# A change to a kernel

A Trainium2 kernel in raw Bass for eight cores. Each change is traced through the code before it is run; then its result is given, and at the end why.

## The inputs

The reference program's inputs, by name, type and shape, before any split over the cores:

~~~text
x: float32 [16, 128, 256]
ctx_512: float32 [16, 128, 64]
L0_xattn_Wc: float32 [256, 256]
L0_xattn_bc: float32 [256]
L0_ffn_gate_w: float32 [8, 256]
L0_ffn_w1: float32 [8, 256, 176]
L0_ffn_w3: float32 [8, 256, 176]
L0_ffn_w2: float32 [8, 176, 256]
L0_ffn_sw1: float32 [256, 352]
L0_ffn_sw3: float32 [256, 352]
L0_ffn_sw2: float32 [352, 256]
L1_ffn_router_w: float32 [256, 32]
L1_ffn_router_bias: float32 [32]
L1_ffn_w_gate: float32 [32, 256, 128]
L1_ffn_w_up: float32 [32, 256, 128]
L1_ffn_w_down: float32 [32, 128, 256]
L1_ffn_sw_gate: float32 [256, 256]
L1_ffn_sw_up: float32 [256, 256]
L1_ffn_sw_down: float32 [256, 256]
L2_xattn_Wq: float32 [256, 256]
L2_xattn_Wkv_expand: float32 [512, 64]
L2_xattn_Wout: float32 [256, 256]
L2_ffn_w_gate_up: float32 [2048, 256]
L2_ffn_w_proj: float32 [256, 1024]
L3_ffn_gate_w: float32 [8, 256]
L3_ffn_gate_bias: float32 [8]
L3_ffn_shared_gw: float32 [704, 256]
L3_ffn_shared_dw: float32 [256, 352]
L3_ffn_up_w: float32 [8, 352, 256]
L3_ffn_down_w: float32 [8, 256, 176]
~~~

## The kernel

This version passes the check below. Parts that the changes do not touch are left out, as marked.

~~~python
from collections import namedtuple
from contextlib import ExitStack
import numpy as np
import concourse.bass as bass
from concourse import mybir
from concourse.alu_op_type import AluOpType as ALU
F32 = mybir.dt.float32
F32R = mybir.dt.float32r
BF16 = mybir.dt.bfloat16
ACT = mybir.ActivationFunctionType
AX = mybir.AxisListType.X
CORES = 8
P = 128
NT = 2
T = NT * P
D = 256
KD = D // P
CD = 64
UNITS = 2 * NT
# ... lines 20 to 25 left out
STRIP = 32
class Attention:
    def __init__(self, name, index, d, ng, own_kv, src, to_x, stats, keys, step):
        self.name, self.index, self.d, self.ng, self.slot = name, index, d, ng, P // ng
        self.own_kv = own_kv
# ... lines 31 to 36 left out
ATT = {
# ... lines 38 to 65 left out
def with_quant(stages, chunks, start):
# ... lines 67 to 69 left out
    at = [start + round(j * (len(stages) - 1 - start) / n) for j in range(n)]
    res = []
    for i, e in enumerate(stages):
        res.append(e)
        for j in range(n):
            if at[j] == i:
                res += [(q, chunks[j - late], 0) for q, late in (("Qk", 2), ("Qs", 1), ("Qa", 0), ("Qg", 0))
                        if 0 <= j - late < len(chunks)]
    return res
N_GU = KD * 2 * 8 * P
TQ_G = 64
TQ_C = 512
N_TQ = (N_GU + 8 * D) // TQ_C
# ... lines 83 to 89 stand in the diff
         "A2": with_quant(order(2), range(BEFORE_A2, N_TQ), 0), "A3": with_others(order(4), [("H", i, 0) for i in F3_EARLY], 8, 12)}
TURNED = {a: [e[:2] for e in ORDER[a] if e[0] in ("T", "R", "O", "Qs")] for a in ORDER}
EI = 176
SHARED = 2 * EI
# ... lines 94 to 98 left out
W_UP, W_DOWN, W_C = KD * P, 2 * KD * P, 2 * KD * P + D
# ... lines 100 to 102 left out
F0 = Experts(NB8, 0, 0, 1, 0)
F1 = Experts(NB32, NB8, NB8, 3, 1)
# ... lines 105 to 112 left out
RAW, RING = 4, 8
HELD = 6
DOWN_BEHIND = 3
LAG = 2
# ... lines 117 to 122 left out
    between, after, downs = [], [], []
# ... lines 124 to 139 left out
BETWEEN, AFTER, DOWNS = blocks_of_step(NB8)
# ... lines 141 to 144 left out
def weighed(f):
    return f in (F0, F3)
LIN_N = {"gate0": 8, "wc": 256, "router1": 32, "wq": 256, "wkv": 512, "wout": 256, "gate3": 8}
LIN_K = {k: 1 if k == "wkv" else KD for k in LIN_N}
LIN_AT = {k: sum(LIN_N[j] * LIN_K[j] for j in list(LIN_N)[:i]) for i, k in enumerate(LIN_N)}
LW_C = sum(LIN_N[k] * LIN_K[k] for k in LIN_N)
LW_PARTS = (slice(0, LIN_AT["router1"]), slice(LIN_AT["router1"], LW_C))
TURNS = ["wc", "F0", "F1", "wq", "wout", "F2", "F3"]
TURN_LN = {"F0": 1, "F1": 3, "wq": 4, "F2": 5, "F3": 7}
PRODUCTS = ["wc", "F0", "F1", "wq", "wout", "F3"]
ROUTER = {"F0": "gate0", "F1": "router1", "F3": "gate3"}
FIRST_TILE_EARLY = ("F1", "F3")
KEYS1_AT = 9
# ... lines 158 to 165 stand in the diff
    "ln_xn ln_t ln_hi ln_lo ln_mm ln_out wcb "
    "re wgt wts wtt wtk sel sw "
    "kx kt k2 vu kv_t kv_hi kv_lo kv_mm kv_out ku_hi ku ku_t k2own "
    "axn qh qhi qlo tq q1 f mx rq q2 st ex pv ot tb rd on o qpad "
    "w0 w1 w2 w3 d0 d1 d2 d3 d4 d5 d6 d7 whi wlo gate gu sil mul wb ah al dn y ones sq ss ms rms acc half xhalf "
# ... lines 171 to 179 stand in the diff
def build(nc, x, ctx, lw, bias_c, bias_r, bias_g, wb, qw, out):
    stack = ExitStack()
    with stack:
        def sb(name, shape, dt=F32, where=stack):
            return where.enter_context(nc.sbuf_tensor(name, shape, dt))
        X = sb("X", [P, NT, D])
        CTX = sb("CTX", [P, NT, CD])
        XN = sb("XN", [P, NT, D])
        AO = sb("AO", [P, NT, D])
        XT = sb("XT", [P, 2, KD, T], F32R)
        LW = sb("LW", [P, 2, LW_C], F32R)
        WS = sb("WS", [P, RAW, W_DOWN])
        WH = sb("WH", [P, RING, W_DOWN], F32R)
        WL = sb("WL", [P, RING, W_DOWN], F32R)
        WD = sb("WD", [P, RING, D])
        IDENT = sb("IDENT", [P, P])
        GROUP = sb("GROUP", [P, P], BF16)
        IDENTR = sb("IDENTR", [P, P], F32R)
# ... lines 198 to 223 left out
        KS1 = {"A1": sb("KS1_A1", [P, UNITS, 4 * P], F32R)}
        VU = {"A1": sb("VU_A1", [P, UNITS, 4, STRIP])}
        WQ = sb("WQ", [P, N_GU + NBQ * D], F32R)
        KU = sb("KU", [P, 2, BANK], F32R)
        KK = sb("KK", [P, NT, D])
        KX = KU[:, 0]
        XTC = KU[0:CD, 1].rearrange("p (h t) -> p h t", h=2)
        with ExitStack() as first_keys:
            KS1["A0"] = sb("KS1_A0", [P, UNITS, 2 * P], F32R, first_keys)
            VU["A0"] = sb("VU_A0", [P, UNITS, 2, STRIP], F32, first_keys)
        KS2 = sb("KS2", [P, UNITS, 4, 2, P], F32R)
        VU["A2"] = sb("VU_A2", [P, UNITS, 8, STRIP])
# ... lines 236 to 250 left out
        B = [stack.enter_context(nc.psum_tensor(f"B{i}", [P, BANK], F32)) for i in range(8)]
        S = Semaphores(*(stack.enter_context(nc.semaphore(n)) for n in SEMAPHORES))
# ... lines 253 to 256 left out
        def turn_at(name):
            return NT * TURNS.index(name)
        def turn_bank(name, t):
            return B[(6 if name in FFN else 0) + t]
        def xn_at(name):
            return NT * list(TURN_LN).index(name)
        def mm_at(name):
            return sum(1 if p in FFN else NT for p in PRODUCTS[:PRODUCTS.index(name)])
        def out_at(name):
            return sum(NT for p in PRODUCTS[:PRODUCTS.index(name)] if p not in FFN)
# ... lines 267 to 270 left out
        def tokens(t):
            return bass.ts(t, P)
        def slots(view, a):
            return view.rearrange("p (j g s) -> p j g s", j=4, g=a.ng)
        def heads(view, a):
            return view.rearrange("p (g j d) -> p j g d", g=a.ng, j=4)
# ... lines 277 to 295 stand in the diff
        @block.sync
        def _(sp):
            sp.dma_start(X[:, 0], x[0]).then_inc(S.ld_x0, 16)
            sp.dma_start(CTX[:], ctx.rearrange("b p d -> p b d")).then_inc(S.ld_c, 16)
# ... lines 300 to 304 left out
            def down_weights(idx):
                if idx >= RING:
                    sp.wait_ge(S.dn, step_of(idx - RING) + 1)
                sp.dma_start(WD[:, idx % RING], wb[idx][:, W_DOWN:]).then_inc(DSEM[idx % RING], 16)
            def quant_load(c):
                ge(sp, S.q_g, c - 1)
                sp.dma_start(QA[:, c % 2], qw[:, bass.ts(c, TQ_C)]).then_inc((S.ld_q0, S.ld_q1)[c % 2], 16)
# ... lines 312 to 347 left out
        def _(pool):
# ... lines 349 to 368 left out
            def zero_keys(name):
                nc.gpsimd.memset(KS1[name][:].bitcast(F32), 0.0).then_inc(S.pad, 1)
                const(nc.gpsimd.memset(VU[name][:], 0.0))
            def values(name):
# ... lines 373 to 376 left out
                nc.gpsimd.tensor_copy(VU[name][:, :, :, 0:a.d], of_ctx).then_inc(S.vu, 1)
            def own_values_zero():
                a = ATT["A2"]
                const(nc.gpsimd.memset(VU["A2"][:], 0.0))
                nc.gpsimd.memset(VU["A2"][:, :, :, a.d:a.d + 1], 1.0).then_inc(S.vu, 1)
# ... lines 382 to 385 left out
            def housekeeping(i):
                if i == HOUSE_AT:
                    pool.wait_ge(S.o, UNITS)
# ... lines 389 to 396 left out
            def own_keys(n):
                a, b, u, k = ATT["A2"], n // 2, n % 2, n % 2
                src, dst = heads(KK[:, b, bass.ts(u, P)], a), slots(KU[:, k], a)
                if n == 0:
                    pool.wait_ge(S.kt, 2)
                    pool.wait_ge(S.kv_mm, NT)
                    nc.gpsimd.memset(KU[:].bitcast(F32), -1.0).then_inc(S.pad, 1)
                    pool.wait_ge(S.pad, 4)
                pool.wait_ge(S.kv_out, b + 1)
# ... lines 406 to 409 left out
                nc.gpsimd.tensor_tensor(dst[:, :, :, 2 * a.d:3 * a.d], src, dst[:, :, :, 0:a.d].bitcast(F32),
                                        ALU.subtract).then_inc(S.ku, 1)
            def query_pads(a):
# ... lines 413 to 415 left out
                last.then_inc(S.qpad, 1)
            def split_low(idx):
                pool.wait_ge(S.whi, idx + 1)
                for half in range(2):
                    cols = bass.ts(half, W_UP)
                    last = nc.gpsimd.tensor_tensor(WL[:, idx % RING, cols], WS[:, idx % RAW, cols],
                                                   WH[:, idx % RING, cols].bitcast(F32), ALU.subtract)
                last.then_inc(S.wlo, 1)
            def linear_low(part):
                pool.wait_ge(S.lwh, part + 1)
                cols = LW_PARTS[part]
                nc.gpsimd.tensor_tensor(LW[:, 1, cols], LWRAW[:, cols], LW[:, 0, cols].bitcast(F32), ALU.subtract).then_inc(S.lwl, 1)
# ... lines 428 to 442 left out
            def quant(stage, c):
                k = c % 2
                if stage == "Qd":
                    pool.wait_ge(S.q_s, c + 1)
                    nc.gpsimd.tensor_tensor(QD[:, k], QS[:, k], QU[:, k], ALU.subtract).then_inc(S.q_d, 1)
                if stage == "Qr":
                    pool.wait_ge(S.q_d, c + 1)
                    nc.gpsimd.tensor_tensor(QS[:, k], QU[:, k], QD[:, k], ALU.add).then_inc(S.q_r, 1)
            def beside_attention(a):
                for stage, n, _ in ORDER[a]:
# ... lines 453 to 457 left out
                    if (a, stage, n) == ("A1", "O", 1):
                        root(3, 0)
            def group_ones():
                nc.gpsimd.memset(GROUP[:], 0.0).then_inc(S.group, 1)
                for g in range(P // TQ_G):
                    pool.wait_ge(S.group, g + 1)
                    nc.gpsimd.memset(GROUP[bass.ts(g, TQ_G), bass.ts(g, TQ_G)], 1.0).then_inc(S.group, 1)
                pool.wait_ge(S.group, 1 + P // TQ_G)
            def experts(f):
                for i in range(f.n):
                    for b in downs_of_step(f, i - 1):
                        if f.w + b + RING < NW:
                            split_low(f.w + b + RING)
# ... lines 471 to 478 stand in the diff
            query_pads(ATT["A0"])
            zero_keys("A0")
            for t in range(NT):
                root(0, t)
            values("A0")
# ... lines 484 to 487 left out
            pool.wait_ge(S.qh, UNITS)
            for t in range(NT):
                nc.gpsimd.tensor_tensor(X[:, t], X[:, t], BC[:], ALU.add).then_inc(S.wcb, 1)
            zero_keys("A1")
            values("A1")
# ... lines 493 to 495 left out
            pool.wait_ge(S.ln_xn, xn_at("F0") + NT)
# ... lines 497 to 528 left out
        def _(act):
            def split_high(idx):
                act.wait_ge(WSEM[idx % RAW], 16 * (idx // RAW + 1))
                if idx >= RING:
                    act.wait_ge(S.dn, step_of(idx - RING) + 1)
                nc.scalar.copy(WH[:, idx % RING], WS[:, idx % RAW]).then_inc(S.whi, 1)
            def linear_high(part):
                act.wait_ge(S.ld_lw, 16)
                nc.scalar.copy(LW[:, 0, LW_PARTS[part]], LWRAW[:, LW_PARTS[part]]).then_inc(S.lwh, 1)
# ... lines 538 to 552 left out
            def rounded_mask(n):
                act.wait_ge(S.mask, 2)
                nc.scalar.copy((MQ, MK)[n][:], (KK, AO)[n][:].rearrange("p t d -> p (t d)")).then_inc(S.mask, 1)
            def high(name):
                for t in range(NT):
                    act.wait_ge(S.ln_t, turn_at(name) + t + 1)
                    nc.scalar.copy(XT[:, 0, :, tokens(t)], turn_bank(name, t)[:, 0:D].rearrange("p (c q) -> p c q", c=KD)).then_inc(S.ln_hi, 1)
            def query_high(a, xbase, n):
                b, u = n // 2, n % 2
                if n == 0:
                    act.wait_ge(S.qpad, a.index + 1)
# ... lines 564 to 566 left out
                else:
                    act.wait_ge(S.ln_out, out_at("wq") + b + 1)
                    src = AO[:, b, bass.ts(u, P)]
                nc.scalar.copy(slots(QX[:, n], a)[:, :, :, 2 * a.d:3 * a.d], heads(src, a)).then_inc(S.qhi, 1)
            def quant(stage, c):
                k = c % 2
                if stage == "Qa":
                    act.wait_ge((S.ld_q0, S.ld_q1)[k], 16 * (c // 2 + 1))
                    ge(act, S.q_m, c - 1)
                    ge(act, S.q_r, c - 1)
                    nc.scalar.activation(QU[:, k], QA[:, k], ACT.Abs).then_inc(S.q_a, 1)
                if stage == "Qg":
                    ge(act, S.q_out, c - 1)
                    nc.scalar.activation(QG[:, k], QA[:, k], ACT.Sign).then_inc(S.q_g, 1)
            def attention(a, xbase=None):
# ... lines 582 to 584 left out
                for stage, n, s in ORDER[a.name]:
                    u0, q0 = a.unit + n, a.step + n * a.ng
                    if stage == "T":
# ... lines 588 to 590 left out
                        nc.scalar.copy(QXT1[:, n % 2], B[4 + TURNED[a.name].index(("T", n)) % 2][:]).then_inc(S.q1, 1)
                        if n + 1 < UNITS:
                            query_high(a, xbase, n + 1)
                    if stage == "R":
# ... lines 595 to 597 left out
                        nc.scalar.copy(QXT2[:, n % 2], B[4 + TURNED[a.name].index(("R", n)) % 2][:]).then_inc(S.q2, 1)
# ... lines 599 to 602 left out
                    if stage == "P" and s == a.ng - 1:
# ... lines 604 to 606 left out
                        nc.scalar.copy(OT[:, n % 2, 0:a.ng * P], B[6 + n % 2][:, 0:a.ng * P]).then_inc(S.ot, 1)
                    quant(stage, n)
# ... lines 609 to 612 left out
            def exponentials(f):
                if f is F0:
                    act.wait_ge(S.re, 1)
                    nc.scalar.activation(R8[1][:], R8[0][:], ACT.Exp).then_inc(S.ep, 1)
                else:
                    act.wait_ge(S.ln_mm, mm_at("F1" if f is F1 else "F3") + 1)
                    n = 32 if f is F1 else 8
                    of_all = router_bank("F1" if f is F1 else "F3")[:, 0:NT * n].rearrange("p (t n) -> p t n", t=NT)
                    nc.scalar.activation((RT if f is F1 else R8)[0][:], of_all, ACT.Exp, scale=-1.0).then_inc(S.ep, 1)
# ... lines 622 to 635 stand in the diff
                    act.wait_ge(S.pad, 3)
                    a = ATT["A2"]
                    for g in range(a.ng):
                        row = slice(g * a.slot, (g + 1) * a.slot)
                        last = nc.scalar.copy(KS2[row, n, :, g], B[7][row].rearrange("p (j k) -> p j k", j=4))
                    last.then_inc(S.k2own, 1)
            def experts(f):
                def silu(i):
                    n = f.step + i
                    act.wait_ge(S.gate, n + 1)
                    ge(act, S.mul, n - 2)
                    nc.scalar.activation(SIL[:, n % 3], B[n % 2][:, 0:T], ACT.Silu).then_inc(S.sil, 1)
                def hidden_high(i):
# ... lines 649 to 653 left out
                    nc.scalar.copy(AH[:, n % 3], AV[:, n % HELD]).then_inc(S.ah, 1)
                def token_weights():
                    turned = 1 if f is F0 else 2
                    act.wait_ge(S.wtt, turned)
                    nc.scalar.copy(WT[:], B[4][:, 0:T]).then_inc(S.wtk, 1)
# ... lines 659 to 682 left out
            nc.scalar.copy(IDENTR[:], IDENT[:]).then_inc(S.ident, 1)
# ... lines 684 to 709 left out
        def _(dve):
# ... lines 711 to 722 left out
            def normalise(k, t, cols, signal):
                dve.wait_ge(S.rs, NT * k + t + 1)
                nc.vector.tensor_scalar(XN[:, t, cols], X[:, t, cols], MV[:, t, 0:1], RS[:, t:t + 1],
                                        ALU.subtract, ALU.mult).then_inc(signal, 1)
            def keys(name):
                a, j = ATT[name], key_index(name)
                kx = KX.rearrange("p (c s) -> p c s", s=a.slot)
                of_ctx = CTX[:].rearrange("p b (c d) -> p (b c) d", d=a.d)
                dve.wait_ge(S.ld_c, 16)
                ge(dve, S.kt, j)
# ... lines 733 to 735 left out
                nc.vector.tensor_tensor(kx[:, :, 2 * a.d:3 * a.d], of_ctx, kx[:, :, 0:a.d].bitcast(F32),
                                        ALU.subtract).then_inc(S.kx, 1)
            def turn(name):
                if name in TURN_LN and name not in FIRST_TILE_EARLY:
                    for t in range(NT):
                        normalise(TURN_LN[name], t, slice(0, D), S.ln_xn)
# ... lines 742 to 758 stand in the diff
                    dve.wait_ge(S.ln_out, out_at(name) + t + 1)
                    stats(stats_of, t)
            def largest(v, k):
                most = R8[4]
# ... lines 763 to 780 left out
            def route_of_8(f, part):
                r0, r1, r5 = R8[0][:], R8[1][:], R8[5][:]
                soft = f is F0
                if part == 0 and soft:
                    dve.wait_ge(S.ln_mm, mm_at("F0") + 1)
                    of_all = B[5][:, 0:NT * 8].rearrange("p (t n) -> p t n", t=NT)
                    link(nc.vector.tensor_reduce(R1[:], of_all, AX, ALU.max))
                    nc.vector.tensor_tensor(r0, of_all, R1[:].unsqueeze(2).to_broadcast([P, NT, 8]), ALU.subtract).then_inc(S.re, 1)
# ... lines 789 to 805 left out
            def weights_in_two(v, at, n):
                high, low = WTS[:, :, at:at + n], WTS[:, :, HALF_E + at:HALF_E + at + n]
                link(nc.vector.tensor_copy(high, v))
                nc.vector.tensor_tensor(low, v, high.bitcast(F32), ALU.subtract).then_inc(S.wgt, 1)
# ... lines 810 to 839 left out
            def queries(a, n):
                b, cols = n // 2, bass.ts(n % 2, P)
                qx = slots(QX[:, n], a)
                if a.src == "x":
                    normalise(a.stats, b, cols, S.axn)
                    src = heads(XN[:, b, cols], a)
                    nc.vector.tensor_scalar(qx[:, :, :, 0:a.d], heads(X[:, b, cols], a), MV[:, b, 0:1], RS[:, b:b + 1],
                                            ALU.subtract, ALU.mult).then_inc(S.qh, 1)
                else:
                    src = heads(AO[:, b, cols], a)
                    dve.wait_ge(S.ln_out, out_at("wq") + b + 1)
                    nc.vector.tensor_copy(qx[:, :, :, 0:a.d], src).then_inc(S.qh, 1)
                dve.wait_ge(S.qh, a.unit + n + 1)
                nc.vector.tensor_tensor(qx[:, :, :, a.d:2 * a.d], src, qx[:, :, :, 0:a.d].bitcast(F32),
                                        ALU.subtract).then_inc(S.qlo, 1)
            def quant(stage, c, bank=None, by_dve=False):
                k = c % 2
                if stage == "Qs":
                    dve.wait_ge(S.q_sum, c + 1)
                    ge(dve, S.q_k, c - 1)
                    nc.vector.tensor_scalar(QS[:, k], bank[:], 1.0 / TQ_G, 1e-8, ALU.mult, ALU.max).then_inc(S.q_s, 1)
                if stage == "Qd":
                    if by_dve:
                        dve.wait_ge(S.q_s, c + 1)
                        nc.vector.tensor_tensor(QD[:, k], QS[:, k], QU[:, k], ALU.subtract).then_inc(S.q_d, 1)
                    dve.wait_ge(S.q_d, c + 1)
                    ge(dve, S.q_out, c - 1)
                    nc.vector.tensor_tensor(QM[:, k], QD[:, k], QU[:, k], ALU.is_lt).then_inc(S.q_m, 1)
                if stage == "Qr":
                    if by_dve:
                        nc.vector.tensor_tensor(QS[:, k], QU[:, k], QD[:, k], ALU.add).then_inc(S.q_r, 1)
                    dve.wait_ge(S.q_r, c + 1)
                    dve.wait_ge(S.q_m, c + 1)
                    nc.vector.tensor_tensor(QM[:, k], QM[:, k], QS[:, k], ALU.mult).then_inc(S.q_k, 1)
                if stage == "Qo":
                    dve.wait_ge(S.q_k, c + 1)
# ... lines 876 to 884 stand in the diff
                for stage, n, s in ORDER[a.name]:
                    u0, q0 = a.unit + n, a.step + n * a.ng
                    if stage == "F":
                        dve.wait_ge(S.f, q0 + s + 1)
# ... lines 889 to 893 left out
                        if n < 2 and s == a.ng - 1:
                            queries(a, n + 2)
                    if stage == "O":
                        b, cols = n // 2, bass.ts(n % 2, P)
# ... lines 898 to 902 left out
                        got = bank[:, 0:a.ng * P].rearrange("p (g j c) -> p g j c", g=a.ng, j=4)
                        rd = RD[:, n % 2, 0:4 * a.ng].rearrange("p (g j) -> p g j", j=4)
                        nc.vector.reciprocal(rd, got[:, :, :, a.d]).then_inc(S.rd, 1)
                        dve.wait_ge(S.rd, u0 + 1)
                        dst = ON[:, n % 2] if a.to_x else AO[:, b, cols]
                        done = nc.vector.tensor_tensor(dst.rearrange("p (g j d) -> p g j d", g=a.ng, j=4), got[:, :, :, 0:a.d],
# ... lines 909 to 914 left out
                        if a.to_x and n % 2:
                            dve.wait_ge(S.o, u0 + 1)
                            stats(to_stats, b)
                    if stage == "Qs":
                        quant("Qs", n, B[4 + TURNED[a.name].index(("Qs", n)) % 2])
                    if stage == "Qk":
                        for part in ("Qd", "Qr", "Qo"):
# ... lines 922 to 928 stand in the diff
                    dve.wait_ge(S.gu, n + 1)
                    dve.wait_ge(S.sil, n + 1)
                    ge(dve, S.dn, n - HELD + 1)
                    nc.vector.tensor_tensor(AV[:, n % HELD], B[2 + n % 2][:, 0:T], SIL[:, n % 3], ALU.mult).then_inc(S.mul, 1)
                def weigh(i):
# ... lines 934 to 936 left out
                    nc.vector.tensor_tensor(AV[:, n % HELD], B[4][:, 0:T], AV[:, n % HELD], ALU.mult).then_inc(S.sw, 1)
                def low(i):
                    n = f.step + i
                    dve.wait_ge(S.ah, i + 1)
                    ge(dve, S.dn, n - 2)
                    nc.vector.tensor_tensor(AL[:, n % 3], AV[:, n % HELD], AH[:, n % 3].bitcast(F32), ALU.subtract).then_inc(S.al, 1)
                def add(i):
                    n = f.step + i
                    dve.wait_ge(S.dn, n + 1)
                    ge(dve, S.y, i)
# ... lines 947 to 953 stand in the diff
                            last = nc.vector.scalar_tensor_tensor(out=X[:, t], in0=got, scalar=WGT[:, t, i - 2:i - 1],
                                                                  in1=X[:, t], op0=ALU.mult, op1=ALU.add)
                    last.then_inc(S.y, 1)
                def route(part):
                    if f is F1:
# ... lines 959 to 964 left out
                for i in range(f.n):
                    late = [b for b in BETWEEN[i] if b < i] if weighed(f) else []
                    for b in late:
                        weigh(b)
                    mul(i)
                    if weighed(f):
                        for b in BETWEEN[i] + AFTER[i]:
                            if b not in late:
# ... lines 973 to 977 left out
                    if f is F1:
                        if i < 4:
                            route(i + 2)
                        if i >= LAG + 1:
                            add(i - LAG - 1)
                        if i == KEYS2_AT:
# ... lines 984 to 992 stand in the diff
                    add(f.n - LAG - 1)
                    dve.wait_ge(S.y, f.n - LAG)
                    for t in range(NT):
                        for i in range(f.n - LAG, f.n):
                            dve.wait_ge(S.dn, f.step + i + 1)
                            last = nc.vector.scalar_tensor_tensor(out=X[:, t], in0=down_bank(i)[:, bass.ts(t, D)],
                                                                  scalar=WGT[:, t, i - 2:i - 1], in1=X[:, t], op0=ALU.mult, op1=ALU.add)
# ... lines 1000 to 1005 stand in the diff
                if f is F2:
                    dve.wait_ge(S.ss, f.n)
                    for t in range(NT):
                        nc.vector.tensor_scalar(R1[:, t:t + 1], B[4 + t][:, 0:1], 1.0 / (f.n * P), RMS_EPS,
                                                ALU.mult, ALU.add).then_inc(S.ms, 1)
                finish(f, 0, to_stats)
            def finish(f, t, to_stats):
                at = NT * (F0, F2, F3).index(f) + t
                if t:
                    dve.wait_ge(S.dn, f.step + f.n)
                else:
                    dve.wait_ge(S.half, at // NT + 1)
                if f is F2:
                    dve.wait_ge(S.rms, t + 1)
                    done = nc.vector.scalar_tensor_tensor(out=X[:, t], in0=B[6 + t][:, 0:D], scalar=RI[:, t:t + 1],
# ... lines 1021 to 1024 left out
                if to_stats:
                    dve.wait_ge(S.acc, at + 1)
                    stats(to_stats, t)
            nc.vector.memset(XT[:, 0].bitcast(F32), 1.0)
            nc.vector.memset(ONES[:], 1.0).then_inc(S.ones, 1)
            for t in range(NT):
                dve.wait_ge((S.ld_x0, S.ld_x1)[t], 16)
                stats(0, t)
                if t == 0:
                    keys("A0")
            attention(ATT["A0"])
            turn("wc")
            product("wc", 1)
            turn("F0")
            experts(F0, 2)
# ... lines 1040 to 1047 stand in the diff
            turn("F2")
            experts(F2, 6)
            attention(ATT["A3"], 7, F2)
            turn("F3")
# ... lines 1052 to 1054 left out
        def _(pe):
            def three(res, l_hi, l_lo, r_hi, r_lo, first=True, last=True):
                nc.tensor.matmul(res, l_hi, r_hi, start=first, stop=False)
                nc.tensor.matmul(res, l_hi, r_lo, start=False, stop=False)
                return nc.tensor.matmul(res, l_lo, r_hi, start=False, stop=last)
            def keep_clock(n, bank, by, of):
                for _ in range(n):
                    nc.tensor.matmul(bank[:, 0:of.shape[1]], by, of, start=True, stop=True)
            def keys(name, bank):
                j = key_index(name)
                pe.wait_ge(S.kx, j + 1)
# ... lines 1066 to 1073 stand in the diff
                        pe.wait_ge(S.ln_xn, xn_at(name) + t + 1)
                        src = XN
                    else:
                        a = ATT["A0" if name == "wc" else "A2"]
                        pe.wait_ge(S.o, a.unit + 2 * t + 2)
                        src = AO
                    for c in range(KD):
                        last = nc.tensor.transpose(turn_bank(name, t)[:, tokens(c)], src[:, t, tokens(c)], IDENT[:])
                    last.then_inc(S.ln_t, 1)
                    if t == 0 and name in FIRST_TILE_EARLY:
                        keep_clock(IDLE_TURN[name], B[1], IDENTR[:], KS1["A1"][:, 0])
                        router(name, 0)
                    elif name in FFN and (t == 0 or name == "F2"):
                        keep_clock(2, B[1], IDENTR[:], KS1["A0" if name == "F0" else "A1"][:, 0])
            def router(name, *tiles):
                n, at = LIN_N[ROUTER[name]], LIN_AT[ROUTER[name]]
                if name == "F1":
                    pe.wait_ge(S.lwl, len(LW_PARTS))
                for t in tiles:
                    res = router_bank(name)[:, bass.ts(t, n)]
                    for part in range(2):
                        pe.wait_ge((S.ln_hi, S.ln_lo)[part], turn_at(name) + t + 1)
                        for c in range(KD):
                            x, w = XT[:, part, c, tokens(t)], bass.ds(at + c * n, n)
                            last = nc.tensor.matmul(res, x, LW[:, 0, w], start=part == t == c == 0,
                                                    stop=part == 1 and c == KD - 1, skip_group_check=True)
                            if part == 0:
# ... lines 1101 to 1110 stand in the diff
                        w = bass.ds(LIN_AT[name] + c * n, n)
                        last = three(res, XT[:, 0, c, tokens(t)], XT[:, 1, c, tokens(t)], LW[:, 0, w], LW[:, 1, w],
                                     c == 0, c == KD - 1)
                    last.then_inc(S.ln_mm, 1)
            def quant(c, bank):
                pe.wait_ge(S.group, 1 + P // TQ_G)
                pe.wait_ge(S.q_a, c + 1)
                nc.tensor.matmul(bank[:], GROUP[:], QU[:, c % 2], start=True, stop=True).then_inc(S.q_sum, 1)
            def attention(a):
                def turned(stage, n):
                    k = TURNED[a.name].index((stage, n))
# ... lines 1122 to 1124 left out
                def queries(stage, n, signal):
                    bank = turned(stage, n)
                    for j in range(4):
                        last = nc.tensor.transpose(bank[:, tokens(j)], QX[:, n, tokens(j)].bitcast(F32), IDENT[:])
                    last.then_inc(signal, 1)
# ... lines 1130 to 1162 left out
                pe.wait_ge(S.k2, a.keys == "A1" and 2 or 1)
                pe.wait_ge(S.vu, {"A0": 1, "A1": 2, "A2": 3}[a.keys])
                for stage, n, s in ORDER[a.name]:
                    if stage == "T":
                        pe.wait_ge(S.qlo, a.unit + n + 1)
                        pe.wait_ge(S.qhi, a.unit + n + 1)
                        queries("T", n, S.tq)
                    elif stage == "F":
                        for_maxima(n, s)
                    elif stage == "R":
                        pe.wait_ge(S.mx, a.step + (n + 1) * a.ng)
                        queries("R", n, S.rq)
                    elif stage == "S":
                        pe.wait_ge(S.q2, a.unit + n + 1)
                        if a.own_kv:
                            pe.wait_ge(S.k2own, n + 1)
                        scores(n, s)
                    elif stage == "P":
                        values(n, s)
                    elif stage == "Qs":
                        quant(n, turned("Qs", n))
                    elif stage == "K":
                        keep_clock(n, B[3], IDENTR[:], KS1["A1" if a.index else "A0"][:, 0])
                    elif stage == "O":
                        bank = turned("O", n)
                        if n == UNITS - 1:
                            keep_clock(IDLE_LAST, B[1], IDENTR[:], KS1["A1" if a.index else "A0"][:, 0])
                        pe.wait_ge(S.ot, a.unit + n + 1)
                        for g in range(a.ng):
                            last = nc.tensor.transpose(bank[:, tokens(g)], OT[:, n % 2, tokens(g)], IDENT[:])
                        last.then_inc(S.tb, 1)
# ... lines 1194 to 1214 stand in the diff
            def experts(name):
                f = FFN[name]
                def gate_up(i):
                    n = f.step + i
                    if f is F2:
                        pe.wait_ge(S.q_out, N_TQ)
                    else:
                        pe.wait_ge(*low_done(f.w + i))
                        k = (f.w + i) % RING
                    ge(pe, S.sil, n - 1)
                    if i == 0 and f is not F2:
                        router(name, *range(name in FIRST_TILE_EARLY, NT))
                    for bank, side, signal in ((B[n % 2], 0, S.gate), (B[2 + n % 2], 1, S.gu)):
# ... lines 1228 to 1234 left out
                        for part in range(2):
                            if i == 0 and side == 0:
                                pe.wait_ge((S.ln_hi, S.ln_lo)[part], turn_at(name) + NT)
                            for c in range(KD):
                                x, first, final = XT[:, part, c], part == 0 and c == 0, part == 1 and c == KD - 1
# ... lines 1240 to 1243 left out
                                at = bass.ds(side * W_UP + c * P, P)
# ... lines 1245 to 1253 left out
                def weights_to_units(i):
                    if i == 2:
                        pe.wait_ge(S.wtk, 1 if f is F0 else 2)
                        pe.wait_ge(S.sel, 1)
                    ge(pe, S.sw, routed_at(f, i))
                    nc.tensor.matmul(B[4][:, 0:T], SEL8[:, bass.ts(i, P)], WT[:], start=True, stop=True).then_inc(S.wb, 1)
                def down(i):
                    n = f.step + i
                    if f is F2:
                        pe.wait_ge(S.al, i + 1)
                        w = WQ[:, bass.ds(N_GU + i * D, D)]
                        for t in range(NT):
                            res = B[6 + t][:, 0:D]
                            nc.tensor.matmul(res, AH[:, n % 3, tokens(t)], w, start=i == 0, stop=False)
                            last = nc.tensor.matmul(res, AL[:, n % 3, tokens(t)], w, start=False, stop=i == f.n - 1)
                        last.then_inc(S.dn, 1)
                        return
                    if f is not F1 and i >= 2:
                        pe.wait_ge(S.sw, routed_at(f, i) + 1)
                    else:
                        pe.wait_ge(S.mul, n + 1)
# ... lines 1275 to 1285 stand in the diff
                def squares(i):
                    pe.wait_ge(S.sq, i + 1)
                    for t in range(NT):
                        last = nc.tensor.matmul(B[4 + t][:, 0:2], SQ[:, i % 2, tokens(t)], ONES[:], start=i == 0, stop=i == f.n - 1)
                    last.then_inc(S.ss, 1)
                def last_downs():
                    for t in range(NT):
                        for i in range(f.n - 1 - LAG, f.n):
                            n = f.step + i
                            if f is F2:
# ... lines 1296 to 1298 left out
                                w, res = WQ[:, bass.ds(N_GU + i * D, D)], B[6 + t][:, 0:D]
                                nc.tensor.matmul(res, AH[:, n % 3, tokens(t)], w, start=False, stop=False)
                                last = nc.tensor.matmul(res, AL[:, n % 3, tokens(t)], w, start=False, stop=i == f.n - 1)
                            else:
                                idx = f.w + i
                                if t == 0:
                                    pe.wait_ge(S.sw, routed_at(f, i) + 1)
                                    pe.wait_ge(DSEM[idx % RING], 16 * (idx // RING + 1))
# ... lines 1307 to 1314 left out
                behind = LAG + 1 if f is F2 else LAG
                for i in range(f.n + behind):
# ... lines 1317 to 1327 left out
                    elif i >= behind:
                        squares(i - behind)
                        down(i - behind)
                    if weighed(f) and i == TURN_AT:
                        weights_turned()
                    if f is F0 and i == KEYS1_AT:
                        ge(pe, S.q_s, sum(1 for j in QUANT_AT[F0][0] if j + 1 < KEYS1_AT))
                        keys("A1", B[5])
                    for stage, c in quant_stages(f, i):
                        if stage == "Qs":
                            if f is F0 and i >= KEYS1_AT:
                                pe.wait_ge(S.k2, 2)
                            elif f is F0:
# ... lines 1341 to 1349 stand in the diff
            of_ones = XT[:, 0].rearrange("p c t -> p (c t)")
            keep_clock(IDLE_START, B[1], XT[:, 0, 0, 0:P], of_ones)
            pe.wait_ge(S.ident, 2)
            keys("A0", B[0])
            keep_clock(IDLE_KEYS, B[1], XT[:, 0, 0, 0:P], of_ones)
            attention(ATT["A0"])
            turn("wc")
            product("wc")
            turn("F0")
            experts("F0")
            keep_clock(IDLE_ATT["A1"], B[1], IDENTR[:], KS1["A1"][:, 0])
# ... lines 1361 to 1368 stand in the diff
            product("wout")
            turn("F2")
            experts("F2")
            keep_clock(IDLE_ATT["A3"], B[1], IDENTR[:], KS1["A1"][:, 0])
            attention(ATT["A3"])
            turn("F3")
# ... lines 1375 to 1377 left out
def _blocks(gate, up, down):
    n = -(-gate.shape[1] // P)
    res = np.zeros((n, P, W_C), np.float32)
    def padded(w):
        full = np.zeros((n * P, D), np.float32)
        full[:w.shape[0]] = w
        return full
    for at, w in ((0, gate), (W_UP, up)):
# ... lines 1386 to 1426 left out
~~~

## The check

Each version is built for the chip and then run in the instruction-level simulator with its race detector on. The run must end, and the outputs must be finite and agree with the reference within bounds. A version can fail by a data race, a semaphore race, a deadlock, NaN or inf, wrong values, a read of memory that it has not written, or a refusal by the build. The simulator fills memory that was never written with NaN and refuses most reads of bytes that still belong to an earlier tile. The race detector takes semaphore waits and drains, with what follows from them, as order. Queue order serves between TensorE's matmuls and transposes, except in the row-tile case below; on another engine it does not order a compute instruction's write after an earlier compute instruction's read, whatever the distance. It also counts as data races, when nothing orders them, two engines on one PSUM bank and 32-partition quadrant, reads included; two matmuls from different row tiles of one tiling mode into one bank and quadrant; and two Pool instructions in which different Q7 cores both read or both write the same 16 partitions, the cores being counted from each operand's start partition. A wait on an engine's compute instruction covers its earlier compute instructions. Most reads of SBUF or PSUM bytes last written under another tensor's name are refused, padding included.

## Change 1, to the kernel above

~~~diff
--- before.py
+++ after.py
@@ -83,7 +83,7 @@
 SPLIT_IN_A0, SPLIT_IN_WC = 4, 6
 F1_EARLY, F3_EARLY = range(19, 22), range(53, 56)
 H_START, H_EVERY = 11, 3
-TQ_F0, TQ_A1, TQ_F1 = 3, 2, 5
+TQ_F0, TQ_A1, TQ_F1 = 3, 0, 7
 BEFORE_A2 = TQ_F0 + TQ_A1 + TQ_F1
 ORDER = {"A0": with_others(order(2), [("H", i, 0) for i in range(SPLIT_IN_A0)] + [("L", 0, 0)], H_START, H_EVERY),
          "A1": with_others(with_quant(order(4), range(TQ_F0, TQ_F0 + TQ_A1), 4), [("H", i, 0) for i in F1_EARLY], 18, 12),
@@ -158,8 +158,7 @@
 HOUSE_AT = 5
 MASKS_AT = (10, 12)
 KEYS2_AT = 4
-KEYS2_UNITS = range(KEYS2_AT + 5, KEYS2_AT + 5 + 3 * UNITS, 3)
-DOWN_BANKS = 3
+KEYS2_UNITS = range(KEYS2_AT + 4, KEYS2_AT + 4 + 3 * UNITS, 3)
 SEMAPHORES = (
     "ld_x0 ld_x1 ld_c ld_b ld_lw st_out0 st_out1 const ident mask pad lwh lwl chain "
     "bn ag ve rs ep "
@@ -171,9 +170,8 @@
     "ld_q0 ld_q1 group q_a q_g q_sum q_s q_d q_m q_r q_k q_out"
 ).split()
 Semaphores = namedtuple("Semaphores", SEMAPHORES)
-QUANT_AT = {F0: (range(3, 3 + 3 * TQ_F0, 3), 0), F1: ((9, 13, 16, 19, 22)[:TQ_F1], TQ_F0 + TQ_A1)}
+QUANT_AT = {F0: (range(3, 3 + 3 * TQ_F0, 3), 0), F1: ((7, 11, 15, 19, 23, 26, 29), TQ_F0 + TQ_A1)}
 QUANT_STEPS = (("Qa", 0), ("Qg", 1), ("Qs", 1), ("Qd", 2), ("Qr", 3), ("Qo", 4))
-BEHIND_POOL = ("Qd", "Qr", "Qo")
 def ge(eng, semaphore, value):
     if value > 0:
         eng.wait_ge(semaphore, value)
@@ -277,19 +275,15 @@
         def turned_before(a, k):
             stage, n = TURNED[a.name][k - 2]
             return {"T": S.q1, "R": S.q2, "O": S.o, "Qs": S.q_s}[stage], (0 if stage == "Qs" else a.unit) + n + 1
-        def quant_stages(f, i, behind=0):
+        def quant_stages(f, i):
             if f not in QUANT_AT:
                 return []
             steps, first = QUANT_AT[f]
-            at = [(stage, i - late - (behind if stage in BEHIND_POOL else 0)) for stage, late in QUANT_STEPS]
-            return [(stage, first + steps.index(j)) for stage, j in at if j in steps]
-        def quant_before(i):
-            steps, first = QUANT_AT[F1]
-            return first + sum(1 for j in steps if j + 1 < i)
+            return [(stage, first + steps.index(i - late)) for stage, late in QUANT_STEPS if i - late in steps]
         def router_bank(name):
             return B[3 if name in FIRST_TILE_EARLY else 5]
         def down_bank(i):
-            return B[4 + i % DOWN_BANKS]
+            return B[4 + i % 2]
         def key_index(name):
             return {"A0": 0, "A1": 1}[name]
         block = stack.enter_context(nc.Block())
@@ -471,8 +465,6 @@
                     if f is F0:
                         housekeeping(i)
                     if f is F1:
-                        for stage, c in quant_stages(f, i):
-                            quant(stage, c)
                         if i in KEYS2_UNITS:
                             own_keys(KEYS2_UNITS.index(i))
             identity()
@@ -622,14 +614,15 @@
             def own_keys(at):
                 if at == 0:
                     act.wait_ge(S.kv_t, 1)
-                    nc.scalar.copy(XTC[:, 0], B[7][0:CD, 0:T]).then_inc(S.kv_hi, 1)
-                if at in (3, 5):
-                    a, t = ATT["A2"], at // 2 - 1
+                    nc.scalar.copy(XTC[:, 0], B[6][0:CD, 0:T]).then_inc(S.kv_hi, 1)
+                if at == 3:
+                    a = ATT["A2"]
                     act.wait_ge(S.vu, 3)
-                    act.wait_ge(S.kv_mm, t + 1)
-                    of_v = B[7][:, D:].rearrange("p (u h d) -> p u h d", u=2, d=a.d)
-                    nc.scalar.copy(VU["A2"][:, 2 * t:2 * t + 2, :, 0:a.d], of_v)
-                    nc.scalar.copy(KK[:, t], B[7][:, 0:D]).then_inc(S.kv_out, 1)
+                    for t in range(NT):
+                        act.wait_ge(S.kv_mm, t + 1)
+                        of_v = B[6 + t][:, D:].rearrange("p (u h d) -> p u h d", u=2, d=a.d)
+                        nc.scalar.copy(VU["A2"][:, 2 * t:2 * t + 2, :, 0:a.d], of_v)
+                        nc.scalar.copy(KK[:, t], B[6 + t][:, 0:D]).then_inc(S.kv_out, 1)
                 if at + KEYS2_AT - 4 in KEYS2_UNITS:
                     n = KEYS2_UNITS.index(at + KEYS2_AT - 4)
                     act.wait_ge(S.ku_t, n + 1)
@@ -742,17 +735,19 @@
                 for t in range(NT):
                     if name in FIRST_TILE_EARLY and t:
                         normalise(TURN_LN[name], t, slice(0, D), S.ln_xn)
-                    dve.wait_ge(S.ln_hi, turn_at(name) + t + 1)
-                    hi = XT[:, 0, :, tokens(t)]
-                    nc.vector.tensor_tensor(XT[:, 1, :, tokens(t)], turn_bank(name, t)[:, 0:D].rearrange("p (c q) -> p c q", c=KD),
-                                            hi.bitcast(F32), ALU.subtract).then_inc(S.ln_lo, 1)
+                    low_part(name, t)
+            def low_part(name, t):
+                dve.wait_ge(S.ln_hi, turn_at(name) + t + 1)
+                hi = XT[:, 0, :, tokens(t)]
+                nc.vector.tensor_tensor(XT[:, 1, :, tokens(t)], turn_bank(name, t)[:, 0:D].rearrange("p (c q) -> p c q", c=KD),
+                                        hi.bitcast(F32), ALU.subtract).then_inc(S.ln_lo, 1)
+            def query_source(t):
+                dve.wait_ge(S.ln_mm, mm_at("wq") + t + 1)
+                nc.vector.tensor_copy(AO[:, t], B[2 + t][:, 0:D]).then_inc(S.ln_out, 1)
             def product(name, stats_of=None):
                 for t in range(NT):
                     dve.wait_ge(S.ln_mm, mm_at(name) + t + 1)
                     got = B[2 + t][:, 0:D]
-                    if name == "wq":
-                        nc.vector.tensor_copy(AO[:, t], got).then_inc(S.ln_out, 1)
-                        continue
                     if name == "wc":
                         dve.wait_ge(S.wcb, t + 1)
                     nc.vector.tensor_tensor(X[:, t], got, X[:, t], ALU.add).then_inc(S.ln_out, 1)
@@ -876,9 +871,10 @@
                     dve.wait_ge(S.q_g, c + 1)
                     nc.vector.tensor_tensor(WQ[:, bass.ts(c, TQ_C)], QM[:, k], QG[:, k], ALU.mult).then_inc(S.q_out, 1)
             def attention(a, to_stats=None, before=None):
-                dve.wait_ge(S.qpad, a.index + 1)
-                for n in range(2):
-                    queries(a, n)
+                if not a.own_kv:
+                    dve.wait_ge(S.qpad, a.index + 1)
+                    for n in range(2):
+                        queries(a, n)
                 if before is not None:
                     finish(before, 1, a.stats)
                 on = a.index // 2 * UNITS
@@ -922,7 +918,7 @@
                             quant(part, n)
             def own_keys():
                 dve.wait_ge(S.kv_hi, 1)
-                nc.vector.tensor_tensor(XTC[:, 1], B[7][0:CD, 0:T], XTC[:, 0].bitcast(F32), ALU.subtract).then_inc(S.kv_lo, 1)
+                nc.vector.tensor_tensor(XTC[:, 1], B[6][0:CD, 0:T], XTC[:, 0].bitcast(F32), ALU.subtract).then_inc(S.kv_lo, 1)
             def experts(f, to_stats=None):
                 def mul(i):
                     n = f.step + i
@@ -947,7 +943,7 @@
                     if i == 2:
                         dve.wait_ge(S.wgt, f.route + 1)
                     for t in range(NT):
-                        got = B[4 + i % DOWN_BANKS][:, bass.ts(t, D)]
+                        got = B[4 + n % 2][:, bass.ts(t, D)]
                         if i < 2:
                             last = nc.vector.tensor_tensor(X[:, t], got, X[:, t], ALU.add)
                         else:
@@ -984,9 +980,9 @@
                             own_keys()
                     if f is F0 and i == KEYS1_AT - 1:
                         keys("A1")
-                    for stage, c in quant_stages(f, i, 1 if f is F1 else 0):
+                    for stage, c in quant_stages(f, i):
                         if stage in ("Qs", "Qd", "Qr", "Qo"):
-                            quant(stage, c, B[5 if f is F0 else 7], f is F0)
+                            quant(stage, c, B[5 if f is F0 else 6], True)
                 if f is F2:
                     low(f.n - 1)
                 if f is F1:
@@ -1000,6 +996,8 @@
                             if i < f.n - 1:
                                 link(last)
                         last.then_inc(S.xhalf, 1)
+                        if t:
+                            normalise(to_stats, 0, slice(0, D), S.ln_xn)
                         dve.wait_ge(S.xhalf, t + 1)
                         stats(to_stats, t)
                     return
@@ -1040,8 +1038,14 @@
             attention(ATT["A1"], 3, F0)
             turn("F1")
             experts(F1, 4)
-            turn("wq")
-            product("wq")
+            low_part("wq", 0)
+            normalise(TURN_LN["wq"], 1, slice(0, D), S.ln_xn)
+            query_source(0)
+            dve.wait_ge(S.qpad, ATT["A2"].index + 1)
+            queries(ATT["A2"], 0)
+            low_part("wq", 1)
+            queries(ATT["A2"], 1)
+            query_source(1)
             attention(ATT["A2"])
             turn("wout")
             product("wout", 5)
@@ -1066,8 +1070,8 @@
                 for n in range(UNITS):
                     last = nc.tensor.transpose(bank[:, tokens(n)], KX[:, tokens(n)].bitcast(F32), IDENT[:])
                 last.then_inc(S.kt, 1)
-            def turn(name):
-                for t in range(NT):
+            def turn(name, *tiles):
+                for t in tiles or range(NT):
                     if name not in FIRST_TILE_EARLY and t == (name in ("wc", "wout")):
                         keep_clock(IDLE_TURN[name], B[1] if name in FFN or name == "wq" else B[3], IDENTR[:], KS1["A0" if name in ("wc", "F0") else "A1"][:, 0])
                     if name in TURN_LN:
@@ -1101,10 +1105,10 @@
                                 nc.tensor.matmul(res, x, LW[:, 1, w], start=False, stop=False, skip_group_check=True)
                 if t == NT - 1:
                     last.then_inc(S.ln_mm, 1)
-            def product(name):
+            def product(name, *tiles):
                 pe.wait_ge(S.lwl, 1 if name == "wc" else len(LW_PARTS))
                 n = LIN_N[name]
-                for t in range(NT):
+                for t in tiles or range(NT):
                     pe.wait_ge(S.ln_lo, turn_at(name) + t + 1)
                     res = B[2 + t][:, 0:n]
                     for c in range(KD):
@@ -1194,21 +1198,19 @@
             def own_keys(at):
                 if at == 0:
                     for t in range(NT):
-                        last = nc.tensor.transpose(B[7][0:CD, tokens(t)], CTX[:, t], IDENT[:])
+                        last = nc.tensor.transpose(B[6][0:CD, tokens(t)], CTX[:, t], IDENT[:])
                     last.then_inc(S.kv_t, 1)
-                if at in (2, 4):
-                    t = at // 2 - 1
+                if at == 2:
                     pe.wait_ge(S.kv_lo, 1)
-                    ge(pe, S.kv_out, t)
                     w = bass.ds(LIN_AT["wkv"], LIN_N["wkv"])
-                    three(B[7][:], XTC[:, 0, tokens(t)], XTC[:, 1, tokens(t)], LW[0:CD, 0, w],
-                          LW[0:CD, 1, w]).then_inc(S.kv_mm, 1)
+                    for t in range(NT):
+                        three(B[6 + t][:], XTC[:, 0, tokens(t)], XTC[:, 1, tokens(t)], LW[0:CD, 0, w],
+                              LW[0:CD, 1, w]).then_inc(S.kv_mm, 1)
                 if at + KEYS2_AT - 3 in KEYS2_UNITS:
                     n = KEYS2_UNITS.index(at + KEYS2_AT - 3)
                     pe.wait_ge(S.ku, n + 1)
                     pe.wait_ge(S.kv_out, NT)
                     ge(pe, S.k2own, n)
-                    ge(pe, S.q_s, quant_before(at + KEYS2_AT))
                     for j in range(4):
                         last = nc.tensor.transpose(B[7][:, tokens(j)], KU[:, n % 2, tokens(j)].bitcast(F32), IDENT[:])
                     last.then_inc(S.ku_t, 1)
@@ -1275,11 +1277,11 @@
                     idx = f.w + i
                     pe.wait_ge(DSEM[idx % RING], 16 * (idx // RING + 1))
                     if f is F1:
-                        ge(pe, S.y, i - DOWN_BANKS + 1)
+                        ge(pe, S.y, i - 1)
                     for t in range(NT):
                         hidden = AV[:, n % HELD, tokens(t)]
                         if f is F1:
-                            last = nc.tensor.matmul(B[4 + i % DOWN_BANKS][:, bass.ts(t, D)], hidden, WD[:, idx % RING], start=True, stop=True)
+                            last = nc.tensor.matmul(B[4 + n % 2][:, bass.ts(t, D)], hidden, WD[:, idx % RING], start=True, stop=True)
                         else:
                             last = nc.tensor.matmul(B[6 + t][:, 0:D], hidden, WD[:, idx % RING], start=i == 0, stop=i == f.n - 1)
                     last.then_inc(S.dn, 1)
@@ -1341,9 +1343,8 @@
                                 pe.wait_ge(S.re, 1)
                             else:
                                 pe.wait_ge(S.kv_out, NT)
-                                ge(pe, S.k2own, sum(1 for u in KEYS2_UNITS if u + 3 < i))
                             ge(pe, S.q_s, c)
-                            quant(c, B[5 if f is F0 else 7])
+                            quant(c, B[5 if f is F0 else 6])
                     if f is F1:
                         own_keys(i - KEYS2_AT)
             pe.wait_ge(S.ones, 1)
@@ -1361,8 +1362,9 @@
             attention(ATT["A1"])
             turn("F1")
             experts("F1")
-            turn("wq")
-            product("wq")
+            for t in range(NT):
+                turn("wq", t)
+                product("wq", t)
             pe.wait_ge(S.mask, 4)
             attention(ATT["A2"])
             turn("wout")
~~~

### Trace

1. Hunks, in order.
 - TQ_A1 2→0 and TQ_F1 5→7; the sum BEFORE_A2 stays 10.
 - KEYS2_UNITS becomes 8, 11, 14, 17; DOWN_BANKS goes.
 - QUANT_AT[F1] becomes 7, 11, 15, 19, 23, 26, 29; `behind` and quant_before go.
 - F1 downs use B4/B5 instead of B4 to B6.
 - Pool's quant calls in F1 go.
 - ACT, DVE and PE own_keys use B6 and B7.
 - DVE's turn hands its second half to low_part, and the "wq" branch of DVE's product becomes query_source.
 - A2's first two queries move out of attention.
 - DVE takes Qd and Qr in F1 (by_dve True), reading B6.
 - normalise(4, 0) moves into the tail of F1.
 - PE interleaves turn and product of "wq" per tile, and two waits for bank 7 go.

2. Empty chunks in A1. with_quant gets range(3, 3). The line computing n is left out, but lateness 2 requires a nonzero n beyond the chunk count; `0 <= j - late < 0` never holds. TURNED["A1"] loses its Qs entries alike for every engine that indexes it. No entry dangles.

3. Down banks: one helper uses i%2, two sites use n%2 with n = f.step + i. Do they agree? F1.step is NB8. F1_EARLY 19..21 minus RING gives 11..13, the final F0 blocks, so NB8 = 14; F3_EARLY gives 45..47, so F1 has 34. 14 is even, so the parities agree: i=32→B4, i=33→B5.

4. Reuse of those banks. `ge(pe, S.y, i - 1)`: down 2 waits y≥1, add(0) done; down 17 waits 16, add(15) done; down 33 waits 32, add(31) done. DVE runs add(i-3) at step i and `add(f.n - LAG - 1)` = add(31) before the tail, and add(31) needs only down 31. There is no cycle, and each bank is read before it is rewritten.

5. B6 and B7 in F1. The turn of F1 used both; PE's gate_up(0) waits ln_lo for both tiles, which follows ln_hi, so both readers are done.
 - PE i=4 transposes CTX into B6. ACT copies (kv_hi), DVE subtracts after kv_hi (kv_lo); the bank readers are ordered.
 - PE i=6 waits kv_lo and writes B6 and B7.
 - ACT at==3 reads both and raises kv_out to 2.
 - Qs is at PE i=8, 12, 16, 20, 24, 27, 30, each after `pe.wait_ge(S.kv_out, NT)` and `ge(pe, S.q_s, c)`. For c=3 the latter is F0's last; for c=9 it is 9.
 - B7 is now only for key transposes at PE i=11, 14, 17, 20, with kv_out≥2 and k2own≥n.
 The removed cross waits protected a sharing of B7 with quant that no longer exists.

6. KU as XTC: Pool's own_keys(0) at i=8 overwrites KU after kv_mm≥2. Both matmul groups have then read XTC, and kv_lo was met before them. The clobber is closed.

7. Quant by DVE. For c=3: Qs at 8, Qd 9, Qr 10, Qo 11. For c=9 (step 29): Qs 30, Qd 31, Qr 32, Qo 33; the last trip is 33, so Qo fits. At i=30, Qs(9) precedes Qo(8): different k, and Qs(9) needs q_k≥8, chunk 7, done at i=26. In Qd the DVE waits q_s, writes QD, then waits q_d before reading; Qr overwrites QS only after that wait, and waits q_r before the multiply. The Trainium skill (VectorE page) says the drain alone does not make a read-after-write safe, so these waits matter, and all are present.

8. Could q_d or q_r be met by different incrementers? Pool resumes at c=10 in A2 after q_s≥11, whose DVE instruction follows all the F1 increments. The order holds. ACT's Qa(9) needs q_m≥8 and q_r≥8, given at DVE steps 25 and 26; PE's Qs at 30 can follow. SP's load order is left out.

9. Early normalise(4, 0). It waits rs≥9, after stats(4, 0), which had waited xhalf≥1. XN[:,0] was last read by PE transposes of F1, covered by ln_t→ln_hi→DVE. ln_xn gives 5; normalise(4, 1) later gives 6; PE's xn_at("wq") = 4 asks 5 and 6.

10. Interleaving of "wq", checked for a cycle.
 - PE transposes tile 0 into B0; ACT high; DVE low_part(0); PE product 0 into B2.
 - DVE normalises tile 1 with no other need than Pool's `rs`, so PE turn 1 into B1 proceeds after product 0.
 - DVE query_source(0) waits ln_mm first count; queries(A2, 0) wait ln_out first count and their own qh.
 - low_part(1) waits ln_hi from ACT, which is still in high.
 - Product 1 into B3 waits ln_lo second count; query_source(1) follows.
 No printed wait goes backwards. qpad≥3 comes from Pool at a left-out place.

11. own_kv now skips the queries in attention. In attention PE waits k2own only there, and KS2 is the A2 key buffer with two groups, so A2 is the layer skipped; its n=0 and n=1 are issued before the call, and n=2, 3 inside F after query_source(1). Each QX unit is written once.

12. Riskiest: can PE write B3 before query_source(1) has read it? PE's "T" for n=0 and 1 waits qlo of queries issued before query_source(1), so those waits do not cover it. T goes to B4/B5. `pe.wait_ge(S.mx, ...)` at R is a signal from DVE's F reductions, after query_source(1), and covers B3 from R(0) on. What remains is F(0, s) and a "K" stage, whose `keep_clock(n, B[3], ...)` writes B3. The banks of for_maxima and the place of K in order(2) are left out. No printed line shows a B3 write before R(0); none excludes it either.

13. Other banks at A2's start: B1's last reader, low_part(1), is covered by product 1's ln_lo; B2's reader precedes queries(A2, 0), so qlo covers it; B4 to B6 were read by DVE in F1, earlier still; B7's last reader is ACT, whose later ln_hi reaches PE through DVE's ln_lo.

14. Weighing. Parities, counts, bank reuse and the quant chain all close on printed waits. The one open access is PE on B3 beside query_source(1), closed from R(0) on by S.mx, with only left-out lines able to put a write earlier. The forecast is a pass, with a data race on B3 as the alternative.

Verdict before the run: it passes the check (chance of passing: 64 in 100).

### Result

The version failed with a data race.

~~~text
PsumBankConflict: PSUM bank conflict (core 0): DVE READ(B3) and the earlier PE WRITE(B3) both use PSUM bank 3, partitions 0-31, and nothing orders them: the earlier instruction is PE instruction #1111 and engine DVE is only synchronized with PE instructions through #1104.
Prior Instruction I-4446 :  PE Matmult out=[dt.float32@B3_set:[[512, 128], [1, 512]]] in=[dt.float32r@KS1_A1_set:[[2048, 128], [1, 512]], dt.float32r@IDENTR_set:[[128, 128], [1, 128]]] start_tensor_calc=True stop_tensor_calc=True tile_size=(128, 128) tile_position=(0, 0) 
Current Instruction I-2393 : DVE TensorCopy wait:S[ln_mm]>=6 out=[dt.float32@AO_set+256:[[512, 128], [1, 256]]] in=[dt.float32@B3_set:[[512, 128], [1, 256]]]  update:S[ln_out]++1
~~~

## Trying a fix

Step 12 found it: DVE I-2393, waiting `ln_mm` >= 6, is `query_source(1)`; PE #1111 (I-4446, `KS1_A1`/`IDENTR` into B3) is likely A2's "K" `keep_clock`. DVE's wait reaches only PE #1104. PE must wait for the second "wq" `ln_out` before attention, covering early F too.

~~~diff
--- before.py
+++ after.py
@@ -1367,4 +1367,5 @@
                 product("wq", t)
             pe.wait_ge(S.mask, 4)
+            pe.wait_ge(S.ln_out, out_at("wq") + NT)
             attention(ATT["A2"])
             turn("wout")
~~~

The new wait asks for 2 + 2 = 4, which only `query_source(1)` completes, so every B3 write of A2 follows its read. DVE reaches that copy with nothing from PE beyond product 1; `qpad` comes from Pool, so no printed cycle appears. The early queries and the tile-by-tile order stay. The remaining risk is a second fault hidden behind this one, in the moved quantisation or in left-out lines; the printed waits there close. Chance of passing: 85 in 100.

The patched version passed the check.

The pass confirms that the new wait orders PE's B3 writes in A2 after `query_source(1)`; the patched version was not run on a chip. It cures the race with more order than K needs: T(0) and T(1) now wait for that copy too, so their overlap with it is given up. A wait in the "K" branch for `a.own_kv` would be narrower, untested, and would leave uncovered an F placed before K that writes B3, if there is one. The bank and operands in the message fit the K branch's `keep_clock`, but its place in `ORDER["A2"]` and other lines of PE's attention are left out, so that K is the writer stays an inference.

## Why change 1 failed

A PE write that is to follow a DVE read of the same PSUM bank and quadrant must be ordered after that read, by a wait on something that DVE signals with it or with a later compute instruction or drain, directly or through other engines. Before the change `product("wq")` copied both tiles before `attention` issued any query, so `qlo` covered the B3 read.

A chip can be harmed: the Trainium skill's PSUM page measures a colliding read returning wrong data with error 1004, and a K finishing first would replace the product. How often this happens was not measured.

The trace in hindsight. Step 14's forecast went wrong; the statements of step 12 hold. Step 12 reached the right place, and step 14 still called that access open, yet forecast a pass on the chance that the left-out lines put no B3 write before R(0). Of the printed waits on DVE's queries, a K placed before R(0) can have only those on `qlo` behind it, and step 12 had shown that those do not cover `query_source(1)`.

The printed code gave the warning: the K branch has no wait of its own, its bank is hard-wired to B3 for every layer, and the DVE order `queries(ATT["A2"], 1)` then `query_source(1)` puts the last B3 read after every DVE signal that T(0) and T(1) are printed to need.

Step 1 counts two removed waits for bank 7, but there are three: the diff also removes PE's `ge(pe, S.kv_out, t)`, which is not needed once the two kv products use B6 and B7.

To carry over. When a PSUM read is moved behind the instructions whose signals release the next phase on PE, check every PE write to that bank, clock-keeping matmuls with discarded results included, for an order after the moved read: a wait at the write or earlier in PE's queue that reaches, directly or through other engines, an increment on that read or on a later compute instruction or drain of its engine.
